# A change to a kernel

A Trainium2 kernel in raw Bass. Each change is traced through the code before it is run; then its result is given, and at the end why.

## The inputs

The reference program's inputs, by name, type and shape:

~~~text
x: float32 [64, 64, 128]
ctx_1024: float32 [64, 64, 128]
L0_attn_w_qkv: float32 [384, 128]
L0_attn_w_out: float32 [128, 128]
L0_xattn_q_w: float32 [128, 128]
L0_xattn_q_b: float32 [128]
L0_xattn_k_w: float32 [128, 128]
L0_xattn_k_b: float32 [128]
L0_xattn_v_w: float32 [128, 128]
L0_xattn_v_b: float32 [128]
L0_xattn_o_w: float32 [128, 128]
L0_xattn_o_b: float32 [128]
L0_ffn_router_w: float32 [128, 8]
L0_ffn_w1: float32 [8, 128, 128]
L0_ffn_w2: float32 [8, 128, 128]
L0_ffn_shared_gate_up: float32 [128, 256]
L0_ffn_shared_down: float32 [128, 128]
L0_ffn_shared_gate_w: float32 [128, 1]
~~~

## The kernel

This version passes the check below. Parts that the changes do not touch are left out, as marked.

~~~python
from contextlib import ExitStack
import numpy as np
import concourse.bass as bass
from concourse import mybir
ALU = mybir.AluOpType
ACT = mybir.ActivationFunctionType
F32 = mybir.dt.float32
F16 = mybir.dt.float16
BF16 = mybir.dt.bfloat16
AX_X = mybir.AxisListType.X
P = 128
D = 128
H, DH, S = 16, 8, 64
TOKENS = 64 * S
TILES = 4
G = TILES * P
NG = TOKENS // G
E = 8
PAIRS = H // 2
# ... lines 20 to 23 left out
W_SCALE = 256.0
# ... lines 25 to 27 left out
W_GATE, W_UP = W_1 + E, W_1 + E + 1
W_2 = W_UP + 1
W_DOWN = W_2 + E
W_OA = W_DOWN + 1
W_OB = W_OA + 4
NW = W_OB + 4
NW16 = W_UP + 1
# ... lines 35 to 43 stand in the diff
        def sb(name, shape, dt=F32):
            return ctx.enter_context(nc.sbuf_tensor(name, shape, dt))
        def sem(name):
            return ctx.enter_context(nc.semaphore(name))
        w = sb("w", [P, NW, D])
# ... lines 49 to 55 stand in the diff
        masks = sb("masks", [P, 4, S], BF16)
        den_ones = sb("den_ones", [P, 8, 32])
# ... lines 58 to 61 left out
        seg = sb("seg", [P, TILES, E])
        xt = sb("xt", [P, G])
        ct = sb("ct", [P, G])
        xn = sb("xn", [P, TILES, D])
        xt16, ct16 = sb("xt16", [P, 2, G], F16), sb("ct16", [P, 2, G], F16)
# ... lines 67 to 71 left out
        v_block = {a: sb("v_block" + a, [P, TILES, PAIRS, 32]) for a in "AB"}
# ... lines 73 to 85 left out
        mean_var = sb("mean_var", [P, TILES, 2])
        rstd = sb("rstd", [P, TILES])
        veps = sb("veps", [P, TILES])
        eps = sb("eps", [P, TILES])
        x1 = sb("x1", [P, TILES, D])
        x1b = sb("x1b", [P, TILES, D])
# ... lines 92 to 94 left out
        x3 = sb("x3", [P, TILES, D])
        logit = sb("logit", [P, TILES, E + 1])
        top = sb("top", [P, TILES, 8])
        small = [sb(f"small{k}", [P, TILES, E]) for k in range(6)]
        col = [sb(f"col{k}", [P, TILES]) for k in range(4)]
        gate = sb("gate", [P, TILES, E + 1])
        act_h = sb("act_h", [P, 2, G])
        sh_h = sb("sh_h", [P, G])
        moe_sum = sb("moe_sum", [P, TILES, D])
        bank = [ctx.enter_context(nc.psum_tensor(f"bank{i}", [P, 512], F32)) for i in range(BANKS)]
        scratch = {a: nc.dram_tensor("split_" + a, [4, P, G], F16).ap() for a in "AB"}
        score_bank, t_bank = bank[0:2], bank[2:4]
        ctx_bank, y_bank, den_bank, side_bank = bank[4], bank[5], bank[6], bank[7]
        expert_bank = bank[4:6]
        def per_attention(name):
# ... lines 110 to 119 stand in the diff
        xt_in, ct_in, xn_in, stored = sem("xt_in"), sem("ct_in"), sem("xn_in"), sem("stored")
        q_written, k_written = per_attention("q_written"), per_attention("k_written")
        v_written, v_placed = per_attention("v_written"), per_attention("v_placed")
# ... lines 123 to 125 left out
        roped_ready, rope_sum_ready = sem("roped_ready"), sem("rope_sum_ready")
# ... lines 127 to 131 left out
        ctx_written, ctx_kept = per_attention("ctx_written"), per_attention("ctx_kept")
# ... lines 133 to 138 left out
        res_ready, rstd_ready, normed = ({a: sem(name + a) for a in norms}
                                         for name in ("res_ready", "rstd_ready", "normed"))
        stats_ready, var_ready = ({a: sem(name + a) for a in norms} for name in ("stats_ready", "var_ready"))
        veps_ready = {a: sem("veps_ready" + a) for a in norms}
        biased = sem("biased")
        logits_written, logit_ready, exp_ready = sem("logits_written"), sem("logit_ready"), sem("exp_ready")
# ... lines 145 to 151 stand in the diff
            step(0, a=True, b=False, c=False, nxt=True)
            step(1, a=True, b=True, c=False, nxt=True)
            with eng.Fori(2, NG - 1) as n:
                step(n, a=True, b=True, c=True, nxt=True)
            step(NG - 1, a=True, b=True, c=True, nxt=False)
            step(NG, a=False, b=True, c=True, nxt=False)
            step(NG + 1, a=False, b=False, c=True, nxt=False)
        @block.sync
        def _(sp):
            sp.dma_start(xt[:], x_t[0]).then_inc(first_in, 16)
            sp.dma_start(w[:, 0:W_QB], weights[:, 0:W_QB]).then_inc(first_in, 16)
            sp.dma_start(ident[:], c_ident).then_inc(first_in, 16)
# ... lines 164 to 170 stand in the diff
                sp.dma_start(xn[:], x[0]).then_inc(xn_in, 16)
            def expert_loads():
                sp.dma_start(rw[:], router).then_inc(experts_in, 16)
                sp.dma_start(w[:, W_1:W_OA], weights[:, W_1:W_OA]).then_inc(experts_in, 16)
            def carry(n):
                if not isinstance(n, int):
                    sp.sem_inc(carried, 1)
            def stack_rows(a, part):
                base, order, rows, done = ((0, (0, 0, 1), q_rows, scores_stacked) if part == "q" else
                                           (2, (0, 1, 0), k_rows, t_stacked))
                for s, hl in enumerate(order):
                    src = scratch[a][base + hl].rearrange("(g r) t -> r g t", g=4)
                    sp.dma_start(rows[a][32 * s:32 * s + 32], src).then_inc(done[a], 16)
            def stack_blocks(a, part):
                base, order, blocks, done = ((0, (0, 0, 1), q_block, t_stacked) if part == "q" else
                                             (2, (0, 1, 0), k_block, scores_stacked))
                for s, hl in enumerate(order):
                    src = scratch[a][base + hl].rearrange("(g r) t -> r g t", g=4)
                    for r in range(4):
                        sp.dma_start(blocks[a][32 * s + 8 * r:32 * s + 8 * r + 8, :, r, :],
                                     src[8 * r:8 * r + 8]).then_inc(done[a], 16)
# ... lines 192 to 199 left out
            def step(n, a, b, c, nxt):
# ... lines 201 to 245 left out
                if nxt:
# ... lines 247 to 250 left out
                    carry(n)
                    sp.dma_start(ct[:], ctx_t[n + 1]).then_inc(ct_in, 16)
                if a:
                    sp.wait_ge(split_ready["B"], 2 * n + 2)
                    carry(n)
                    spill("B", "q")
                    sp.wait_ge(spilled["B"], 32 * n + 32)
# ... lines 258 to 263 stand in the diff
            spill("A", "k")
            sp.wait_ge(zeroed["A"], ZERO_FILLS)
# ... lines 266 to 268 left out
            other_loads()
            stack_rows("A", "k")
# ... lines 271 to 277 stand in the diff
            pool.memset(half_neg[:], -0.5).then_inc(pool_const, 1)
            pool.memset(eps[:], EPS).then_inc(pool_const, 1)
            pool.memset(seg[:], 1.0).then_inc(pool_const, 1)
            pool.wait_ge(pool_const, 3)
            pool.memset(seg[:, :, 0:1], 0.0).then_inc(pool_const, 1)
# ... lines 283 to 289 stand in the diff
                    .then_inc(rope_sum_ready, 1)
                pool.wait_ge(rope_sum_ready, 2 * n + k)
                pool.wait_ge(hi_ready["B"], 2 * n + k)
                pool.tensor_tensor(split[part + "B"][:, 1, :], rope_sum[:], split[part + "B"][:, 0, :],
                                   ALU.subtract).then_inc(split_ready["B"], 1)
            def inverse_root(n, j):
                pool.wait_ge(var_ready[j], 4 * n + 4)
# ... lines 297 to 305 stand in the diff
                if nxt:
                    pool.wait_ge(xt_hi, n + 2)
                    pool.tensor_tensor(xt16[:, 1, :], xt[:], xt16[:, 0, :], ALU.subtract).then_inc(xt_split, 1)
                if a:
                    pool.wait_ge(ct_hi, n + 1)
                    pool.tensor_tensor(ct16[:, 1, :], ct[:], ct16[:, 0, :], ALU.subtract).then_inc(ct_split, 1)
                if not b and not c:
                    pool.wait_ge(loaded, 16 * N_LOADS)
# ... lines 314 to 319 left out
                    pool.wait_ge(res_ready["B"], m + 1)
                if a:
# ... lines 322 to 333 stand in the diff
                pe.matmul(dst, weights16[:, 0, slot, :], moving16[:, 0, :], start=True, stop=False)
                pe.matmul(dst, weights16[:, 0, slot, :], moving16[:, 1, :], start=False, stop=False)
                return pe.matmul(dst, weights16[:, 1, slot, :], moving16[:, 0, :], start=False, stop=True)
            def project(slot, moving):
                return three_products(side_bank[:, :], w16, slot, moving)
            def project_rows(dst, source16, moving16):
                width = moving16[0].shape[-1]
                for t in range(TILES):
# ... lines 342 to 345 left out
                    mm = pe.matmul(out, source16[:, 1, tokens], moving16[0], start=False, stop=True)
# ... lines 347 to 349 left out
            def turn(dst, source):
                for t in range(TILES):
                    mm = pe.transpose(dst[:, t * P:(t + 1) * P], source(t), ident[:])
                return mm
            def half_scores(dst, t, half, a, rows, blocks, mask):
# ... lines 355 to 359 left out
                for gg in range(2):
                    g = 2 * half + gg
                    for b in range(2):
                        lo = t * P + 64 * b
                        mm = pe.matmul(dst[64 * b:64 * b + 64, gg * 256:gg * 256 + 256],
# ... lines 365 to 373 left out
            def turn_maxima(n, a):
                pe.wait_ge(max_ready[a], 8 * n + 8)
                for t in range(TILES):
                    mm = pe.transpose(side_bank[0:H, t * P:(t + 1) * P], neg_max[a][:, t, :], ident[:])
# ... lines 378 to 405 left out
            def spread_sums(n, a, u):
# ... lines 407 to 410 left out
                for k in range(4):
                    for part in (inv_hi, inv_lo):
                        mm = pe.matmul(y_bank[:, k * P:(k + 1) * P], spread[:, 4 * u + k, :], part[:],
                                       start=(part is inv_hi), stop=(part is inv_lo))
                mm.then_inc(spread_written[a], 1)
            def out_project(n, a, slot):
                pe.wait_ge(ctx_s_ready[a], 2 * n + 2)
                for t in range(TILES):
                    for i in range(2):
                        for b in range(2):
                            mm = pe.matmul(y_bank[64 * b:64 * b + 64, t * P:(t + 1) * P],
# ... lines 422 to 424 left out
            def expert(n, e):
                if e < E:
                    pe.wait_ge(silu_ready, (E + 1) * n + e + 1)
                    source = act_h[:, e % 2, :]
                else:
                    pe.wait_ge(sh_ready, n + 1)
                    source = sh_h[:]
                if e == 0:
                    pe.wait_ge(ctx_kept["B"], 2 * n + 2)
                elif e == 1:
                    pe.wait_ge(res_ready["B"], n + 1)
                elif e < 6:
                    pe.wait_ge(expert_added, (E + 1) * n + e - 1)
                elif e < 8:
                    pe.wait_ge(expert_added, (E + 1) * n + e)
                out_bank = expert_bank[e % 2 if e < 7 else e - 7]
                for t in range(TILES):
                    mm = pe.matmul(out_bank[:, t * P:(t + 1) * P], source[:, t * P:(t + 1) * P],
                                   w[:, W_2 + e, :], start=True, stop=True)
                mm.then_inc(expert_written, 1)
            def hidden(n, e):
                if e >= 2:
                    pe.wait_ge(silu_ready, (E + 1) * n + e - 1)
                three_products(t_bank[e % 2][:, :], w16, W_1 + e, x2t16).then_inc(h_written, 1)
            def up(n):
                pe.wait_ge(silu_ready, (E + 1) * n + E)
                three_products(t_bank[1][:, :], w16, W_UP, x2t16).then_inc(up_written, 1)
            def step(n, a, b, c, nxt):
                m, k = n - 1, n - 2
# ... lines 454 to 465 stand in the diff
                        pe.wait_ge(max_ready["A"], 8 * n + 8)
                    scores(m, "B", 0)
                if nxt:
# ... lines 469 to 477 stand in the diff
                    expert(k, 2)
                    hidden(k, 4)
                if nxt:
                    pe.wait_ge(split_ready["A"], 2 * n + 3)
                    project(W_KA, xt16).then_inc(k_written["A"], 1)
# ... lines 483 to 499 left out
                if a:
                    pe.wait_ge(t_stacked["A"], STACK * n + STACK)
                    if c:
                        pe.wait_ge(silu_ready, (E + 1) * k + 6)
# ... lines 504 to 521 left out
                if b:
                    if a:
                        pe.wait_ge(probs_ready["A"], 8 * n + 8)
                    elif c:
                        pe.wait_ge(expert_added, (E + 1) * k + 6)
# ... lines 527 to 532 left out
                if b:
                    t_scores(m, "B", 1)
                    if a:
                        pe.wait_ge(ctx_kept["A"], 2 * n + 2)
                        pe.wait_ge(inv_step["A"], 2 * n + 1)
                    context(m, "B", 0)
# ... lines 539 to 544 stand in the diff
                    context(m, "B", 1)
                if a:
# ... lines 547 to 554 left out
                if a:
                    pe.wait_ge(roped_ready, 4 * n + 2)
                    project_v(W_VB, ct16).then_inc(v_written["B"], 1)
                if c:
                    if b:
# ... lines 560 to 565 stand in the diff
                    spread_sums(m, "B", 0)
                if a:
# ... lines 568 to 576 stand in the diff
                    pe.wait_ge(v_placed["B"], 2 * n + 2)
# ... lines 578 to 584 stand in the diff
                        pe.wait_ge(max_ready["B"], 8 * m + 8)
                    else:
                        pe.wait_ge(max_ready["A"], 8 * n + 8)
                    scores(n + 1, "A", 0)
                if a:
                    pe.wait_ge(roped_ready, 4 * n + 3)
# ... lines 591 to 598 stand in the diff
                    expert(k, 7)
                if nxt:
                    scores(n + 1, "A", 2)
                if c:
                    if b:
                        pe.wait_ge(res_ready["B"], m + 1)
                    expert(k, 8)
                if nxt:
                    pe.wait_ge(roped_ready, 4 * n + 4)
                    project_v(W_VA, xt16).then_inc(v_written["A"], 1)
                if b:
                    pe.wait_ge(normed["B"], m + 1)
# ... lines 611 to 613 left out
                if b:
# ... lines 615 to 617 left out
                    project_rows(den_bank, x2t16, (rw16[:, 0, :], rw16[:, 1, :])).then_inc(logits_written, 1)
                if c:
                    pe.wait_ge(expert_added, (E + 1) * k + E + 1)
# ... lines 621 to 623 left out
            project(W_QA, xt16).then_inc(q_written["A"], 1)
            pe.wait_ge(split_ready["A"], 1)
            project(W_KA, xt16).then_inc(k_written["A"], 1)
            pe.wait_ge(split_ready["A"], 2)
            project_v(W_VA, xt16).then_inc(v_written["A"], 1)
            pe.wait_ge(v_placed["A"], 2)
            pe.wait_ge(zeroed["A"], ZERO_FILLS)
            pe.wait_ge(scores_stacked["A"], STACK)
            for t in range(TILES):
                scores(0, "A", t)
            turn_maxima(0, "A")
# ... lines 635 to 646 stand in the diff
                for half in range(2):
                    act.wait_ge(t_written[a], 8 * n + 2 * t + half + 1)
                    act.activation(probs[:, t % 2, half * 512:half * 512 + 512], t_bank[half][:, :],
                                   ACT.Exp, scale=SCALE).then_inc(probs_ready[a], 1)
            def keep_context(n, a, u):
                act.wait_ge(ctx_written[a], 2 * n + u + 1)
                act.copy(ctx_raw[a][:, 2 * u:2 * u + 2, :].rearrange("p t c -> p (t c)"), ctx_bank[:, :])\
                   .then_inc(ctx_kept[a], 1)
            def load_table(function):
                act.activation(warm[:], half_neg[:, 0:1], function).then_inc(warm_written, 1)
            def silu(n, e):
                act.wait_ge(h_written, (E + 1) * n + e + 1)
                if e >= 2:
                    act.wait_ge(expert_written, (E + 1) * n + e - 1)
                act.activation(act_h[:, e % 2, :], t_bank[e % 2][:, :], ACT.Silu,
                               scale=1 / W_SCALE).then_inc(silu_ready, 1)
            def step(n, a, b, c, nxt):
                m, k = n - 1, n - 2
                if nxt:
                    act.wait_ge(v_written["A"], n + 1)
                    if not isinstance(n, int):
                        act.sem_inc(carried_act, 1)
                    act.dma_start(xt[:], x_t[n + 1]).then_inc(xt_in, 16)
                if c:
                    silu(k, 0)
                if a:
                    act.wait_ge(max_turned["A"], n + 1)
                    maxima("A")
                if nxt:
                    act.wait_ge(xt_in, 16 * n + 16)
                    act.copy(xt16[:, 0, :], xt[:]).then_inc(xt_hi, 1)
                if c:
                    silu(k, 1)
                if nxt:
                    act.wait_ge(spilled["A"], 32 * n + 32)
                    act.wait_ge(q_written["A"], n + 2)
                    hi_part("q")
                if c:
                    silu(k, 2)
                    silu(k, 3)
                if a:
                    act.wait_ge(ct_in, 16 * n + 16)
                    if b:
                        act.wait_ge(v_written["B"], n)
                    act.copy(ct16[:, 0, :], ct[:]).then_inc(ct_hi, 1)
                if nxt:
                    act.wait_ge(k_written["A"], n + 2)
                    hi_part("k")
                if c:
                    silu(k, 4)
                    silu(k, 5)
# ... lines 698 to 702 left out
                    exps(n, "A", 0)
                    exps(n, "A", 1)
                    act.wait_ge(probs_used["A"], 4 * n + 1)
                    exps(n, "A", 2)
                    keep_context(n, "A", 0)
                    act.wait_ge(probs_used["A"], 4 * n + 2)
                    exps(n, "A", 3)
# ... lines 710 to 712 left out
                    exps(m, "B", 0)
# ... lines 714 to 718 left out
                    exps(m, "B", 1)
                if b:
                    act.wait_ge(probs_used["B"], 4 * m + 1)
                    exps(m, "B", 2)
                if a:
# ... lines 724 to 726 left out
                    act.copy(split["kB"][:, 0, :], rope_sum[:]).then_inc(hi_ready["B"], 1)
                if b:
                    keep_context(m, "B", 0)
                    act.wait_ge(probs_used["B"], 4 * m + 2)
                    exps(m, "B", 3)
                    if c:
                        load_table(ACT.Silu)
                    keep_context(m, "B", 1)
                if c:
                    silu(k, 6)
                    silu(k, 7)
# ... lines 738 to 755 stand in the diff
            act.wait_ge(first_in, 48)
            weight_hi(W_QA, W_QB)
            act.copy(xt16[:, 0, :], xt[:]).then_inc(xt_hi, 1)
            act.wait_ge(q_written["A"], 1)
# ... lines 760 to 765 stand in the diff
            weight_hi(W_1, NW16)
            act.activation(rw16[:, 0, :], rw[:], ACT.Copy, scale=W_SCALE).then_inc(w_hi_ready, 1)
            steps(step, act)
        @block.vector
        def _(dve):
            def lo_part(part):
                buf = split[part + "A"]
# ... lines 773 to 796 stand in the diff
                    dve.wait_ge(scores_written[a], 8 * n + 2 * t + half + 1)
                    dve.tensor_reduce(
                        neg_max[a][:, t, :].rearrange("p (r g) -> p g r", r=4)[:, 2 * half:2 * half + 2, :],
                        score_bank[half][:, :].rearrange("p (g r k) -> p g r k", g=2, k=S),
                        AX_X, ALU.max, negate=True).then_inc(max_ready[a], 1)
            def inverse_sums(n, a):
                dve.wait_ge(probs_used[a], 4 * n + 4)
                dve.reciprocal(inv_den[:], den_bank[:, 0:P]).then_inc(inv_step[a], 1)
                dve.wait_ge(inv_step[a], 2 * n + 1)
                dve.tensor_tensor(inv_own[:], inv_den[:], own_head[:], ALU.mult).then_inc(inv_step[a], 1)
# ... lines 807 to 809 left out
                dve.tensor_tensor(inv_lo[:], inv_own[:], inv_hi[:], ALU.subtract).then_inc(inv_ready[a], 1)
            def normalise(n, a, u):
                tiles = slice(2 * u, 2 * u + 2)
                dve.wait_ge(ctx_kept[a], 2 * n + u + 1)
                dve.wait_ge(spread_written[a], 2 * n + u + 1)
                dve.tensor_tensor(ctx_n[:, tiles].rearrange("p t i r q -> p (t i r q)"), y_bank[:, :],
                                  ctx_raw[a][:, tiles, :].rearrange("p t c -> p (t c)"),
                                  ALU.mult).then_inc(ctx_n_ready[a], 1)
                dve.wait_ge(ctx_n_ready[a], 2 * n + u + 1)
                dve.tensor_tensor(ctx_s[:, tiles], ctx_n[:, tiles, :, 0, :], ctx_n[:, tiles, :, 1, :],
                                  ALU.add).then_inc(ctx_s_ready[a], 1)
            def statistics(n, j, source):
                for t in range(TILES):
                    dve.bn_stats(stats[:, t, :], source[:, t, :]).then_inc(stats_ready[j], 1)
                dve.wait_ge(stats_ready[j], 4 * n + 4)
                if not isinstance(n, int):
                    dve.sem_inc(carried, 1)
                for t in range(TILES):
                    dve.bn_aggr(mean_var[:, t, :], stats[:, t, :]).then_inc(var_ready[j], 1)
            def normed_rows(n, j, source, dst):
                dve.wait_ge(rstd_ready[j], n + 1)
                for t in range(TILES):
                    ins = dve.tensor_scalar(dst[:, t, :], source[:, t, :], mean_var[:, t, 0:1],
                                            rstd[:, t:t + 1], ALU.subtract, ALU.mult)
                ins.then_inc(normed[j], 1)
            def add_residual(n, j, residual):
                dve.wait_ge(y_written[j], n + 1)
                dve.tensor_tensor(res[:].rearrange("p t d -> p (t d)"), y_bank[:, :],
                                  residual[:].rearrange("p t d -> p (t d)"), ALU.add)\
                   .then_inc(res_ready[j], 1)
                dve.wait_ge(res_ready[j], n + 1)
# ... lines 841 to 880 stand in the diff
                dve.wait_ge(up_written, n + 1)
                dve.scalar_tensor_tensor(out=sh_h[:], in0=t_bank[1][:, :], scalar=1 / W_SCALE,
                                         in1=act_h[:, E % 2, :], op0=ALU.mult, op1=ALU.mult)\
                   .then_inc(sh_ready, 1)
            def add_expert(n, e):
                if e > 0:
                    dve.wait_ge(expert_added, (E + 1) * n + e)
                dve.wait_ge(expert_written, (E + 1) * n + e + 1)
                before = x2 if e == 0 else moe_sum
                for t in range(TILES):
                    ins = dve.scalar_tensor_tensor(
                        out=moe_sum[:, t, :], in0=expert_bank[e % 2 if e < 7 else e - 7][:, t * P:(t + 1) * P],
                        scalar=gate[:, t, e:e + 1], in1=before[:, t, :], op0=ALU.mult, op1=ALU.add)
                ins.then_inc(expert_added, 1)
            def step(n, a, b, c, nxt):
# ... lines 896 to 933 left out
                if a:
                    normed_rows(n, "A", res, x1)
                if b:
# ... lines 937 to 957 stand in the diff
                    shared_hidden(k)
                if b:
                    dve.wait_ge(biased, m + 1)
                    add_residual(m, "B", x1b)
                if c:
                    add_expert(k, 7)
                if b:
                    normed_rows(m, "B", res, x2)
                if nxt:
# ... lines 967 to 986 stand in the diff
                                         in1=w16[:, 0, first:last, :], op0=ALU.mult, op1=ALU.subtract)\
                   .then_inc(w_split, 1)
            def turned_lo(n, a, source, dst):
                dve.wait_ge(x_hi[a], n + 1)
                dve.tensor_tensor(dst[:, 1, :], source[:, :], dst[:, 0, :], ALU.subtract)\
                   .then_inc(xt_ready[a], 1)
            def zero_fills(a):
                dve.memset(q_rows[a][96:128], 0.0).then_inc(zeroed[a], 1)
                dve.memset(k_rows[a][96:128], 1.0).then_inc(zeroed[a], 1)
                dve.memset(v_block[a][:], 0.0).then_inc(zeroed[a], 1)
            dve.memset(k_block["A"][:], 0.0).then_inc(zeroed["A"], 1)
# ... lines 998 to 1000 left out
            lo_part("q")
# ... lines 1002 to 1010 stand in the diff
            for t in range(TILES):
# ... lines 1012 to 1017 stand in the diff
            dve.wait_ge(w_hi_ready, 4)
            weight_lo(W_1, NW16)
            dve.scalar_tensor_tensor(out=rw16[:, 1, :], in0=rw[:], scalar=W_SCALE, in1=rw16[:, 0, :],
                                     op0=ALU.mult, op1=ALU.subtract).then_inc(w_split, 1)
            steps(step, dve)
def constants():
    half = DH // 2
# ... lines 1025 to 1027 left out
    rope = np.concatenate([np.tile(np.concatenate([cos, cos]), (H, 1)),
                           np.tile(np.concatenate([-sin, sin]), (H, 1))], axis=1)
    rope = rope / np.float32(W_SCALE)
    masks = np.zeros((P, 4, S), np.float32)
# ... lines 1032 to 1034 left out
    den_ones = np.zeros((P, TILES, 2, 2, TILES, 2, 2), np.float32)
# ... lines 1036 to 1046 left out
    return dict(rope=rope, c_ident=np.eye(P, dtype=np.float32),
                c_masks=masks.astype(mybir.dt.np(BF16)), c_den_ones=den_ones.reshape(P, 8, 32),
                c_spread=spread.reshape(P, 8, P), c_own_head=own_head.reshape(P, P))
def kernel(**inputs):
# ... lines 1051 to 1057 left out
    def out_slices(m):
# ... lines 1059 to 1062 left out
        return slots.reshape(4, P, D)
    q_w, k_w, v_w = a["L0_xattn_q_w"], a["L0_xattn_k_w"], a["L0_xattn_v_w"]
    gate_up = a["L0_ffn_shared_gate_up"]
    slots = [a["L0_attn_w_qkv"][i * D:(i + 1) * D].T for i in range(3)]
    slots += [q_w.T, swap_halves(q_w).T, k_w.T, swap_halves(k_w).T, v_w.T]
    slots += [*a["L0_ffn_w1"], gate_up[:, :D], gate_up[:, D:], *a["L0_ffn_w2"], a["L0_ffn_shared_down"]]
# ... lines 1069 to 1081 stand in the diff
           for k, v in arrays.items()}
    out = nc.dram_tensor("out", (NG, P, TILES, D), F32, kind="ExternalOutput").ap()
    decoder_layer(nc, out=out, **aps)
    result = run_bass_kernel_spmd(nc, [{"in_" + k: v for k, v in arrays.items()}], core_ids=[0])
    got = result.results[0]["out"]
    return np.ascontiguousarray(got.transpose(0, 2, 1, 3)).reshape(S, S, D)
~~~

## The check

Each version is built for the chip and then run in the instruction-level simulator with its race detector on. The run must end, and the outputs must be finite and agree with the reference within bounds. A version can fail by a data race, a semaphore race, a deadlock, NaN or inf, wrong values, a read of memory that it has not written, or a refusal by the build. The simulator fills memory that was never written with NaN and refuses most reads of bytes that still belong to an earlier tile. The race detector takes semaphore waits and drains, with what follows from them, as order. Queue order serves between TensorE's matmuls and transposes, except in the row-tile case below; on another engine it does not order a compute instruction's write after an earlier compute instruction's read, whatever the distance. It also counts as data races, when nothing orders them, two engines on one PSUM bank and 32-partition quadrant, reads included; two matmuls from different row tiles of one tiling mode into one bank and quadrant; and two Pool instructions in which different Q7 cores both read or both write the same 16 partitions, the cores being counted from each operand's start partition. A wait on an engine's compute instruction covers its earlier compute instructions. Most reads of SBUF or PSUM bytes last written under another tensor's name are refused, padding included.

## Change 1, to the kernel above

~~~diff
--- before.py
+++ after.py
@@ -35,9 +35,9 @@
 ROUTER = 16
 ROWS, BLOCKS = 16 * 3, 16 * 12
 STACK = ROWS + BLOCKS
-N_LOADS = 8
+N_LOADS = 9
 ZERO_FILLS = 5
-def decoder_layer(nc, x, x_t, ctx_t, weights, router, row_consts, biases, c_ident, c_masks,
+def decoder_layer(nc, x, x_t, ctx_t, weights, router, row_consts, v_biases, biases, c_ident, c_masks,
                   c_den_ones, c_spread, c_own_head, out):
     ctx = ExitStack()
     with ctx:
@@ -49,7 +49,9 @@
         w16 = sb("w16", [P, 2, NW16, D], F16)
         rw = sb("rw", [P, E + 1])
         rw16 = sb("rw16", [P, 2, E + 1], F16)
-        rows3 = sb("rows3", [P, 3, D])
+        rows3 = sb("rows3", [P, 2, D])
+        v_bias = sb("v_bias", [P, 2, P])
+        out_bias = sb("out_bias", [P, 1, D])
         bias = sb("bias", [P, 4])
         bias_s = sb("bias_s", [P, 4])
         ident = sb("ident", [P, P])
@@ -110,10 +112,11 @@
             return {a: sem(name + a) for a in "AB"}
         loaded, pool_const = sem("weights_loaded"), sem("pool_const")
         zeroed = per_attention("zeroed")
-        carried, carried_act = sem("waits_carried"), sem("waits_carried_act")
+        carried, carried_act, carried_pool = (sem("waits_carried" + e) for e in ("", "_act", "_pool"))
         warm_written = sem("warm_written")
         w_hi_ready, w_split = sem("w_hi_ready"), sem("w_split")
-        bias_scaled = sem("bias_scaled")
+        bias_scaled, v_bias_projected, out_bias_ready = (sem("bias_scaled"), sem("v_bias_projected"),
+                                                         sem("out_bias_ready"))
         xt_hi, xt_split, ct_hi, ct_split = sem("xt_hi"), sem("xt_split"), sem("ct_hi"), sem("ct_split")
         x_hi = per_attention("x_hi")
         first_in, experts_in = sem("first_in"), sem("experts_in")
@@ -145,7 +148,6 @@
         router_step, gates_ready = sem("router_step"), sem("gates_ready")
         h_written, silu_ready = sem("h_written"), sem("silu_ready")
         up_written, sh_ready = sem("up_written"), sem("sh_ready")
-        x3_free = sem("x3_free")
         expert_written, expert_added = sem("expert_written"), sem("expert_added")
         block = ctx.enter_context(nc.Block())
         def steps(step, eng):
@@ -164,7 +166,7 @@
             def other_loads():
                 sp.dma_start(w[:, W_QB:W_1], weights[:, W_QB:W_1]).then_inc(loaded, 16)
                 sp.dma_start(w[:, W_OA:NW], weights[:, W_OA:NW]).then_inc(loaded, 16)
-                for dst, src in ((rows3, row_consts), (bias, biases), (masks, c_masks), (den_ones, c_den_ones),
+                for dst, src in ((rows3, row_consts), (v_bias, v_biases), (bias, biases), (masks, c_masks), (den_ones, c_den_ones),
                                  (spread, c_spread), (own_head, c_own_head)):
                     sp.dma_start(dst[:], src).then_inc(loaded, 16)
                 sp.dma_start(ct[:], ctx_t[0]).then_inc(ct_in, 16)
@@ -258,6 +260,10 @@
                     carry(n)
                     stack_rows("B", "q")
                     stack_blocks("B", "q")
+                if c:
+                    sp.wait_ge(normed["C"], n - 1)
+                    carry(n)
+                    sp.dma_start(out[n - 2], x3[:]).then_inc(stored, 16)
             sp.wait_ge(split_ready["A"], 1)
             spill("A", "q")
             sp.wait_ge(split_ready["A"], 2)
@@ -271,7 +277,9 @@
             stack_blocks("A", "q")
             expert_loads()
             sp.wait_ge(zeroed["B"], ZERO_FILLS)
+            sp.sem_inc(stored, 16)
             steps(step, sp)
+            sp.wait_ge(stored, 16 * NG + 16)
         @block.gpsimd
         def _(pool):
             pool.memset(q_block["A"][:], 0.0).then_inc(zeroed["A"], 1)
@@ -283,7 +291,6 @@
             pool.wait_ge(xt_hi, 1)
             pool.tensor_tensor(xt16[:, 1, :], xt[:], xt16[:, 0, :], ALU.subtract).then_inc(xt_split, 1)
             pool.memset(q_block["B"][:], 0.0).then_inc(zeroed["B"], 1)
-            pool.sem_inc(x3_free, 1)
             def rope_sum_and_lo(n, part, k):
                 pool.wait_ge(roped_ready, 4 * n + 2 * k)
                 pool.tensor_tensor(rope_sum[:], roped[:, 0, :], roped[:, 1, :], ALU.add)\
@@ -297,9 +304,18 @@
                 pool.tensor_tensor(veps[:], mean_var[:, :, 1], eps[:], ALU.add).then_inc(veps_ready[j], 1)
                 pool.wait_ge(veps_ready[j], n + 1)
                 pool.tensor_tensor(rstd[:], veps[:], half_neg[:], ALU.pow).then_inc(rstd_ready[j], 1)
+            def normed_group(n):
+                pool.wait_ge(rstd_ready["C"], n + 1)
+                if not isinstance(n, int):
+                    pool.sem_inc(carried_pool, 1)
+                for t in range(TILES):
+                    ins = pool.tensor_scalar(x3[:, t, :], moe_sum[:, t, :], mean_var[:, t, 0:1],
+                                             rstd[:, t:t + 1], ALU.subtract, ALU.mult)
+                ins.then_inc(normed["C"], 1)
             def bias_residual(n):
+                pool.wait_ge(out_bias_ready, 1)
                 pool.wait_ge(normed["A"], n + 1)
-                pool.tensor_tensor(x1b[:], x1[:], rows3[:, 1:2, :].to_broadcast([P, TILES, D]), ALU.add)\
+                pool.tensor_tensor(x1b[:], x1[:], out_bias[:].to_broadcast([P, TILES, D]), ALU.add)\
                     .then_inc(biased, 1)
             def step(n, a, b, c, nxt):
                 m, k = n - 1, n - 2
@@ -322,12 +338,11 @@
                     bias_residual(n)
                 if c:
                     inverse_root(k, "C")
-                    pool.wait_ge(normed["C"], k + 1)
-                    pool.dma_start(out[k], x3[:]).then_inc(stored, 16)
                     pool.wait_ge(stored, 16 * k + 16)
-                    pool.sem_inc(x3_free, 1)
+                    if not isinstance(n, int):
+                        pool.sem_inc(carried_pool, 1)
+                    normed_group(k)
             steps(step, pool)
-            pool.wait_ge(stored, 16 * NG)
         @block.tensor
         def _(pe):
             def three_products(dst, weights16, slot, moving16):
@@ -454,12 +469,14 @@
                 if c:
                     hidden(k, 0)
                     hidden(k, 1)
+                if c:
+                    expert(k, 0)
+                    hidden(k, 2)
+                    expert(k, 1)
+                    hidden(k, 3)
                 if a and b:
                     pe.wait_ge(v_placed["A"], 2 * n + 2)
                     turn_maxima(n, "A")
-                if c:
-                    expert(k, 0)
-                    hidden(k, 2)
                 if b:
                     pe.wait_ge(scores_stacked["B"], STACK * m + STACK)
                     if a:
@@ -469,9 +486,6 @@
                     pe.wait_ge(xt_split, n + 2)
                     pe.wait_ge(max_t_ready["A"], n + 1)
                     project(W_QA, xt16).then_inc(q_written["A"], 1)
-                if c:
-                    expert(k, 1)
-                    hidden(k, 3)
                 if b:
                     scores(m, "B", 1)
                 if c:
@@ -539,6 +553,8 @@
                 if a:
                     if c:
                         pe.wait_ge(expert_added, (E + 1) * k + 6)
+                    if not b:
+                        pe.wait_ge(out_bias_ready, 1)
                     spread_sums(n, "A", 0)
                 if b:
                     t_scores(m, "B", 2)
@@ -560,6 +576,9 @@
                         pe.wait_ge(probs_ready["B"], 8 * m + 8)
                     hidden(k, 6)
                     hidden(k, 7)
+                    if b:
+                        pe.wait_ge(ctx_kept["B"], 2 * m + 2)
+                    expert(k, 6)
                 if b:
                     if a:
                         pe.wait_ge(res_ready["A"], n + 1)
@@ -568,9 +587,7 @@
                     pe.wait_ge(normed["A"], n + 1)
                     turn(den_bank, lambda t: x1[:, t, :]).then_inc(x_turned["A"], 1)
                 if c:
-                    if b:
-                        pe.wait_ge(ctx_kept["B"], 2 * m + 2)
-                    expert(k, 6)
+                    hidden(k, 8)
                 if b:
                     spread_sums(m, "B", 1)
                 if a:
@@ -578,7 +595,7 @@
                     pe.wait_ge(xt_ready["A"], n + 1)
                     project(W_QB, x1t16).then_inc(q_written["B"], 1)
                 if c:
-                    hidden(k, 8)
+                    up(k)
                 if nxt:
                     pe.wait_ge(scores_stacked["A"], STACK * n + 2 * STACK)
                     if b:
@@ -591,8 +608,6 @@
                     project(W_QBR, x1t16).then_inc(q_written["B"], 1)
                 if nxt:
                     scores(n + 1, "A", 1)
-                if c:
-                    up(k)
                 if b:
                     out_project(m, "B", W_OB)
                 if c:
@@ -635,12 +650,22 @@
             pe.wait_ge(zeroed["B"], ZERO_FILLS)
             pe.wait_ge(w_split, 2)
             pe.wait_ge(loaded, 16 * N_LOADS)
+            for i in range(2):
+                mm = pe.matmul(y_bank[:, 0:D], v_bias[:, i, :], w[:, W_OB + 2 * i, :],
+                               start=(i == 0), stop=(i == 1))
+            mm.then_inc(v_bias_projected, 1)
             steps(step, pe)
         @block.scalar
         def _(act):
             def hi_part(part):
                 act.activation(split[part + "A"][:, 0, :], side_bank[:, :], ACT.Copy, scale=1 / W_SCALE)\
                    .then_inc(hi_ready["A"], 1)
+            def place_v(a):
+                for b in range(2):
+                    act.activation(v_block[a][64 * b:64 * b + 64, :, :, 16 * b:16 * b + 16],
+                                   side_bank[64 * b:64 * b + 64, :].rearrange("p (t c d) -> p t c d",
+                                                                              t=TILES, d=16),
+                                   ACT.Copy, scale=1 / W_SCALE).then_inc(v_placed[a], 1)
             def maxima(a):
                 act.copy(neg_max_t[a][:], side_bank[0:H, :]).then_inc(max_t_ready[a], 1)
             def exps(n, a, t):
@@ -738,18 +763,26 @@
                 if a:
                     act.wait_ge(x_turned["A"], n + 1)
                     act.copy(x1t16[:, 0, :], den_bank[:, :]).then_inc(x_hi["A"], 1)
+                    act.wait_ge(v_written["B"], n + 1)
+                    place_v("B")
                 if c:
                     silu(k, 8)
                 if a:
                     act.wait_ge(rope_sum_ready, 2 * n + 2)
                     act.copy(split["qB"][:, 0, :], rope_sum[:]).then_inc(hi_ready["B"], 1)
                 if b:
+                    load_table(ACT.Exp)
                     act.wait_ge(x_turned["B"], m + 1)
                     act.copy(x2t16[:, 0, :], t_bank[0][:, :]).then_inc(x_hi["B"], 1)
+                if nxt:
+                    act.wait_ge(v_written["A"], n + 2)
+                    place_v("A")
+                if b:
                     act.wait_ge(logit_ready, m + 1)
                     act.activation(small[0][:], small[1][:], ACT.Exp).then_inc(exp_ready, 1)
                     act.activation(col[0][:].unsqueeze(2), logit[:, :, E:E + 1], ACT.Exp, scale=-1.0)\
                        .then_inc(exp_ready, 1)
+                    load_table(ACT.Silu)
             def weight_hi(first, last):
                 act.activation(w16[:, 0, first:last, :], w[:, first:last, :], ACT.Copy, scale=W_SCALE)\
                    .then_inc(w_hi_ready, 1)
@@ -760,6 +793,9 @@
             hi_part("q")
             act.wait_ge(k_written["A"], 1)
             hi_part("k")
+            act.wait_ge(zeroed["A"], ZERO_FILLS)
+            act.wait_ge(v_written["A"], 1)
+            place_v("A")
             act.wait_ge(loaded, 16 * N_LOADS)
             weight_hi(W_QB, W_1)
             act.wait_ge(experts_in, 32)
@@ -773,24 +809,12 @@
                 dve.scalar_tensor_tensor(out=buf[:, 1, :], in0=side_bank[:, :], scalar=1 / W_SCALE,
                                          in1=buf[:, 0, :], op0=ALU.mult, op1=ALU.subtract)\
                    .then_inc(split_ready["A"], 1)
-            def place_v(a):
-                for b in range(2):
-                    dst = v_block[a][64 * b:64 * b + 64, :, :, 16 * b:16 * b + 16]
-                    src = side_bank[64 * b:64 * b + 64, :].rearrange("p (t c d) -> p t c d", t=TILES, d=16)
-                    if a == "A":
-                        dve.tensor_scalar(dst, src, 1 / W_SCALE, None, ALU.mult).then_inc(v_placed[a], 1)
-                    else:
-                        bv = rows3[64 * b:64 * b + 64, 0, :].rearrange("p (c d) -> p c d", d=16)
-                        for t in range(TILES):
-                            ins = dve.scalar_tensor_tensor(out=dst[:, t], in0=src[:, t], scalar=1 / W_SCALE,
-                                                           in1=bv, op0=ALU.mult, op1=ALU.add)
-                        ins.then_inc(v_placed[a], 1)
             def rotate(s, col_b):
                 dve.scalar_tensor_tensor(
                     out=roped[:, s, :].rearrange("p (b s) -> p b s", s=S),
                     in0=side_bank[:, :].rearrange("p (b s) -> p b s", s=S),
                     scalar=bias_s[:, col_b:col_b + 1],
-                    in1=rows3[:, 2:3, S * s:S * s + S].to_broadcast([P, G // S, S]),
+                    in1=rows3[:, 1:2, S * s:S * s + S].to_broadcast([P, G // S, S]),
                     op0=ALU.add, op1=ALU.mult).then_inc(roped_ready, 1)
             def maxima(n, a, t):
                 for half in range(2):
@@ -841,40 +865,43 @@
                 statistics(n, j, res)
             def bc(a):
                 return a.to_broadcast([P, TILES, E])
-            def router_gates(n):
-                done = [0]
-                def chain(ins):
-                    done[0] += 1
-                    ins.then_inc(router_step, 1)
-                    dve.wait_ge(router_step, ROUTER * n + done[0])
+            done = [0]
+            def chain(n, ins):
+                done[0] += 1
+                ins.then_inc(router_step, 1)
+                dve.wait_ge(router_step, ROUTER * n + done[0])
+            def router_logits(n):
+                done[0] = 0
                 dve.wait_ge(logits_written, n + 1)
-                chain(dve.tensor_scalar(logit[:].rearrange("p t e -> p (t e)"),
-                                        den_bank[:, 0:TILES * (E + 1)], 1 / W_SCALE, None, ALU.mult))
+                chain(n, dve.tensor_scalar(logit[:].rearrange("p t e -> p (t e)"),
+                                           den_bank[:, 0:TILES * (E + 1)], 1 / W_SCALE, None, ALU.mult))
                 if not isinstance(n, int):
                     dve.sem_inc(carried, 1)
                 for t in range(TILES):
                     last = dve.max(top[:, t, :], logit[:, t, 0:E])
-                chain(last)
+                chain(n, last)
+                lg, first = logit[:, :, 0:E], top[:, :, 0:1]
+                dve.tensor_tensor(small[1][:], lg, bc(first), ALU.subtract).then_inc(logit_ready, 1)
+            def router_gates(n):
                 lg, first, second = logit[:, :, 0:E], top[:, :, 0:1], top[:, :, 1:2]
-                dve.tensor_tensor(small[1][:], lg, bc(first), ALU.subtract).then_inc(logit_ready, 1)
-                chain(dve.tensor_tensor(small[2][:], lg, bc(second), ALU.is_gt))
-                chain(dve.tensor_tensor(small[3][:], lg, bc(second), ALU.is_equal))
-                chain(dve.tensor_tensor_scan(small[4][:].rearrange("p t e -> p (t e)"),
-                                             seg[:].rearrange("p t e -> p (t e)"),
-                                             small[3][:].rearrange("p t e -> p (t e)"), 0.0,
-                                             ALU.mult, ALU.add))
-                chain(dve.tensor_tensor(col[1][:].unsqueeze(2), first, second, ALU.is_gt))
-                chain(dve.tensor_scalar(col[1][:], col[1][:], -1.0, 2.0, ALU.mult, ALU.add))
-                chain(dve.tensor_tensor(small[4][:], small[4][:], bc(col[1][:].unsqueeze(2)), ALU.is_le))
-                chain(dve.tensor_tensor(small[4][:], small[4][:], small[3][:], ALU.mult))
-                chain(dve.tensor_tensor(small[4][:], small[4][:], small[2][:], ALU.add))
+                chain(n, dve.tensor_tensor(small[2][:], lg, bc(second), ALU.is_gt))
+                chain(n, dve.tensor_tensor(small[3][:], lg, bc(second), ALU.is_equal))
+                chain(n, dve.tensor_tensor_scan(small[4][:].rearrange("p t e -> p (t e)"),
+                                                seg[:].rearrange("p t e -> p (t e)"),
+                                                small[3][:].rearrange("p t e -> p (t e)"), 0.0,
+                                                ALU.mult, ALU.add))
+                chain(n, dve.tensor_tensor(col[1][:].unsqueeze(2), first, second, ALU.is_gt))
+                chain(n, dve.tensor_scalar(col[1][:], col[1][:], -1.0, 2.0, ALU.mult, ALU.add))
+                chain(n, dve.tensor_tensor(small[4][:], small[4][:], bc(col[1][:].unsqueeze(2)), ALU.is_le))
+                chain(n, dve.tensor_tensor(small[4][:], small[4][:], small[3][:], ALU.mult))
+                chain(n, dve.tensor_tensor(small[4][:], small[4][:], small[2][:], ALU.add))
                 dve.wait_ge(exp_ready, 2 * n + 2)
-                chain(dve.tensor_reduce(col[2][:], small[0][:], AX_X, ALU.add))
-                chain(dve.reciprocal(col[2][:], col[2][:]))
-                chain(dve.tensor_tensor(small[4][:], small[4][:], small[0][:], ALU.mult))
-                chain(dve.tensor_tensor(gate[:, :, 0:E], small[4][:], bc(col[2][:].unsqueeze(2)), ALU.mult))
-                chain(dve.tensor_scalar(col[3][:], col[0][:], 1.0, None, ALU.add))
-                chain(dve.reciprocal(gate[:, :, E:E + 1], col[3][:].unsqueeze(2)))
+                chain(n, dve.tensor_reduce(col[2][:], small[0][:], AX_X, ALU.add))
+                chain(n, dve.reciprocal(col[2][:], col[2][:]))
+                chain(n, dve.tensor_tensor(small[4][:], small[4][:], small[0][:], ALU.mult))
+                chain(n, dve.tensor_tensor(gate[:, :, 0:E], small[4][:], bc(col[2][:].unsqueeze(2)), ALU.mult))
+                chain(n, dve.tensor_scalar(col[3][:], col[0][:], 1.0, None, ALU.add))
+                chain(n, dve.reciprocal(gate[:, :, E:E + 1], col[3][:].unsqueeze(2)))
                 assert done[0] == ROUTER
             def shared_hidden(n):
                 dve.wait_ge(silu_ready, (E + 1) * n + E + 1)
@@ -937,21 +964,19 @@
                     normalise(m, "B", 0)
                 if a:
                     turned_lo(n, "A", den_bank, x1t16)
-                    dve.wait_ge(v_written["B"], n + 1)
-                    place_v("B")
                 if b:
                     normalise(m, "B", 1)
                 if a:
                     dve.wait_ge(rope_sum_ready, 2 * n + 1)
                     dve.wait_ge(q_written["B"], 2 * n + 1)
                     rotate(0, 0)
-                if c:
-                    add_expert(k, 6)
                 if nxt:
                     maxima(n + 1, "A", 0)
                 if a:
                     dve.wait_ge(q_written["B"], 2 * n + 2)
                     rotate(1, 1)
+                if c:
+                    add_expert(k, 6)
                 if nxt:
                     maxima(n + 1, "A", 1)
                 if c:
@@ -967,20 +992,17 @@
                     maxima(n + 1, "A", 2)
                 if b:
                     turned_lo(m, "B", t_bank[0], x2t16)
+                    router_logits(m)
                 if c:
                     add_expert(k, 8)
-                if nxt:
-                    dve.wait_ge(v_written["A"], n + 2)
-                    place_v("A")
+                if c:
+                    dve.wait_ge(expert_added, (E + 1) * k + E + 1)
+                    statistics(k, "C", moe_sum)
+                if b:
+                    router_gates(m)
+                if nxt:
                     maxima(n + 1, "A", 3)
-                if b:
-                    router_gates(m)
-                if c:
-                    dve.wait_ge(expert_added, (E + 1) * k + E + 1)
-                    dve.wait_ge(x3_free, k + 1)
-                    statistics(k, "C", moe_sum)
-                if c:
-                    normed_rows(k, "C", moe_sum, x3)
+                if c:
                     dve.wait_ge(normed["C"], k + 1)
             def weight_lo(first, last):
                 dve.scalar_tensor_tensor(out=w16[:, 1, first:last, :], in0=w[:, first:last, :], scalar=W_SCALE,
@@ -1002,9 +1024,6 @@
             dve.wait_ge(hi_ready["A"], 2)
             lo_part("k")
             zero_fills("A")
-            dve.wait_ge(zeroed["A"], ZERO_FILLS)
-            dve.wait_ge(v_written["A"], 1)
-            place_v("A")
             dve.memset(k_block["B"][:], 0.0).then_inc(zeroed["B"], 1)
             zero_fills("B")
             dve.wait_ge(pool_const, 4)
@@ -1012,6 +1031,9 @@
                 maxima(0, "A", t)
             dve.wait_ge(loaded, 16 * N_LOADS)
             dve.tensor_scalar(bias_s[:], bias[:], W_SCALE, None, ALU.mult).then_inc(bias_scaled, 1)
+            dve.wait_ge(v_bias_projected, 1)
+            dve.tensor_tensor(out_bias[:, 0, :], y_bank[:, 0:D], rows3[:, 0, :], ALU.add)\
+               .then_inc(out_bias_ready, 1)
             dve.wait_ge(bias_scaled, 1)
             dve.wait_ge(w_hi_ready, 2)
             weight_lo(W_QB, W_1)
@@ -1069,13 +1091,14 @@
     slots += [*out_slices(a["L0_attn_w_out"]), *out_slices(a["L0_xattn_o_w"])]
     consts = constants()
     q_b, k_b = a["L0_xattn_q_b"].reshape(D, 1), a["L0_xattn_k_b"].reshape(D, 1)
-    row_consts = np.stack([np.broadcast_to(a["L0_xattn_v_b"], (P, D)), np.broadcast_to(a["L0_xattn_o_b"], (P, D)),
-                           consts.pop("rope")], axis=1)
+    row_consts = np.stack([np.broadcast_to(a["L0_xattn_o_b"], (P, D)), consts.pop("rope")], axis=1)
+    v_b = np.zeros((4, 2, 2, DH, 2, P), np.float32)
+    v_b[:, 0] = a["L0_xattn_v_b"].reshape(2, 4, 2, DH).transpose(1, 2, 3, 0)[..., None]
     arrays = dict(
         x=np.ascontiguousarray(x.transpose(0, 2, 1, 3)), x_t=group_t(a["x"]), ctx_t=group_t(a["ctx_1024"]),
         weights=np.ascontiguousarray(np.stack(slots, axis=1)),
         router=np.concatenate([a["L0_ffn_router_w"], a["L0_ffn_shared_gate_w"]], axis=1),
-        row_consts=row_consts,
+        row_consts=row_consts, v_biases=v_b.reshape(P, 2, P),
         biases=np.concatenate([q_b, swap_halves(q_b), k_b, swap_halves(k_b)], axis=1), **consts)
     nc = bacc.Bacc("TRN2", target_bir_lowering=False, num_devices=1)
     aps = {k: nc.dram_tensor("in_" + k, v.shape, mybir.dt.from_np(v.dtype), kind="ExternalInput").ap()
~~~

### Trace

1. Hunks in order.
   - `N_LOADS` goes from 8 to 9, and `v_biases` is added.
   - `rows3` shrinks to two rows. `v_bias` [P,2,P] and `out_bias` [P,1,D] are new.
   - Semaphores `carried_pool`, `v_bias_projected` and `out_bias_ready` are new; `x3_free` is removed.
   - SP gains the load of `v_bias`, the output store at the end of a step, `sem_inc(stored, 16)` and the final wait.
   - Pool gains `normed_group` (moe_sum to x3), `bias_residual` reads `out_bias`, and the store leaves Pool.
   - PE: experts 0, 1 and 6, `hidden` 2, 3 and 8, and `up` move. A wait on `out_bias_ready` is added in step 0. A preamble matmul pair into `y_bank` is added.
   - ACT: `place_v` moves here from DVE, and table loads are added.
   - DVE: `place_v` and `normed_rows(k,"C")` go, the router is split in two, and `out_bias` is formed in the preamble.
   - Host: `row_consts` loses the V bias, and `v_b` is built.

2. Does the count of 9 agree? `other_loads` issues two weight pieces, then `rows3`, `v_bias`, `bias`, `masks`, `den_ones`, `spread` and `own_head`. That is 2 + 7 = 9, each adding 16 to `loaded`, so `16 * N_LOADS` is 144 and covers all of them.

3. Row indices. `rows3[:,0]` now holds the output bias and `rows3[:,1]` the rope table. `rotate` reads `rows3[:, 1:2, ...]`, and the out_bias add reads `rows3[:, 0, :]`. Both match `np.stack` of two [P,128] arrays.

4. Is the new store protocol sound? SP adds 16 before its steps. Pool's `wait_ge(stored, 16*k+16)` is met for k=0 by that increment alone. For k=1 it needs 32, which is store 0. Store k is issued after `wait_ge(normed["C"], n - 1)`, which is k+1, and this follows Pool's wait for 16k+16, so only one store is in flight. The last wait is 16·NG+16, which is the first increment plus NG stores. `x3` is rewritten only after the previous store has landed. This closes.

5. Could SP's new wait at the end of step n stall PE? `normed["C"]` of k needs `rstd_ready["C"]`, then DVE's `statistics(k,"C")` in step n, then expert 8 of step n. The PE waits seen for SP work in that step, such as `scores_stacked["A"]` at STACK·n+2·STACK, are for DMAs that the printed SP step shape places before the new block. Part of the SP step is left out. No printed cycle.

6. ACT's first `place_v("A")`. It waits `zeroed["A"]` at `ZERO_FILLS` and `v_written["A"]` at 1. DVE reaches `zero_fills("A")` after `hi_ready["A"]` 2, which ACT has already raised with `hi_part("k")`. PE raises `v_written["A"]` after `split_ready["A"]` 2, from DVE's `lo_part("k")`. No cycle. ScalarE may read PSUM and write SBUF. The two calls cover partitions 0-63 and 64-127.

7. The bias matmul: are its operands written? `v_bias` and `w[:, W_OB + 2*i, :]` arrive under `loaded`, and PE waits 144 first. The group is `start` on i=0 and `stop` on i=1, into `y_bank[:, 0:128]`, inside one bank. The DVE add has one PSUM input, which the Trainium skill allows. Whether the row order of `v_b` fits `out_slices` rests on left-out lines.

8. Later write of `y_bank`: `spread_sums(0,"A",0)` in step 0 waits `out_bias_ready` 1 under `if not b`. DVE's read of the bank is therefore over. This closes, provided `out_bias_ready` is ever raised.

9. Is it raised? PE's preamble, after `turn_maxima(0, "A")`, runs in this order:
   - `pe.wait_ge(zeroed["B"], ZERO_FILLS)`
   - `pe.wait_ge(w_split, 2)`
   - `pe.wait_ge(loaded, 16 * N_LOADS)`
   - the two matmuls, then `mm.then_inc(v_bias_projected, 1)`

   DVE's preamble, after `maxima(0, "A", t)`, runs in this order:
   - `dve.wait_ge(loaded, 16 * N_LOADS)`
   - `bias_s`
   - `dve.wait_ge(v_bias_projected, 1)`
   - `out_bias`, `then_inc(out_bias_ready, 1)`
   - `wait_ge(bias_scaled, 1)` and `wait_ge(w_hi_ready, 2)`
   - `weight_lo(W_QB, W_1)`, which increments `w_split`

   So PE needs `w_split` at 2 before it raises `v_bias_projected`, and DVE needs `v_bias_projected` before this `weight_lo`.

10. Which increments make `w_split` 2? The printed ones on DVE are `weight_lo(W_QB, W_1)`, `weight_lo(W_1, NW16)` and the `rw16` low part, all after the new wait. The first range, `W_QA` to `W_QB`, is needed by PE's preamble `project(W_QA, xt16)`. Its low part must be made earlier, among the three left-out lines before `lo_part("q")`. That gives 1.

    Could that place give 2? ACT makes the high parts in four pieces: `weight_hi(W_QA, W_QB)`, `weight_hi(W_QB, W_1)`, `weight_hi(W_1, NW16)` and `rw16`. DVE's waits on `w_hi_ready` at 2 and 4 pair with the later low pieces, so one piece remains for the early place. The value 2 in PE's wait is then the first two pieces, which the step's B projections read. Left-out lines could change this only by an extra increment with no piece of weights to go with it.

11. Run by hand. DVE raises `w_split` to 1, finishes the zero fills, and takes the maxima of tiles 0 to 3. PE turns the maxima, passes `zeroed["B"]`, and stops at `w_split` 2 with the value at 1. DVE passes `loaded` at 144, issues `bias_s`, and stops at `v_bias_projected` 1 with the value at 0. ACT still raises `w_hi_ready` to 2 and on to 4, but nothing consumes it. Neither PE nor DVE can move. In the earlier version DVE went from `bias_s` to `weight_lo(W_QB, W_1)` with no wait on PE here.

12. Remaining places. In the router, `done` is reset in `router_logits` and carried into `router_gates`. The chained operations number 2 + 14 = 16 = `ROUTER`, so the assertion holds. The `small[1]` subtraction is outside the chain as before.

13. `expert(k, 6)` now precedes `spread_sums(m,"B",1)`. It writes `expert_bank[0]`, which is `ctx_bank`, after `ctx_kept["B"]` at 2m+2, so context B has been copied out. `up(k)` follows `hidden(k, 8)` and waits `silu_ready` at 9k+8 for `t_bank[1]`. No fault appears before the stall, since the steps are never entered on PE or DVE.

14. Weighing: the store protocol, the router split and the operands of the new matmul close. The cycle in steps 9 to 11 does not depend on the schedule: PE waits for `w_split` 2 ahead of the bias product, and DVE waits for the bias product ahead of the second `weight_lo`. It is met in the preamble, before any step or output store. The forecast is a deadlock.

Verdict before the run: it deadlocks (chance of passing: 3 in 100).

### Result

The version deadlocked.

~~~text
DeadlockException: Deadlock detected!
simulate(): machine quiescent with 14 timeline(s) still parked — deadlock:
  Core 0: DVE waits for PE, PE waits for DVE.
  The program has branches, so an instruction said to be still to come may never run.
  Core 0: DVE is stuck at I-3744 (TensorTensor, kernel.py:1035): v_bias_projected (Sem111) is 0 and must be >= 1. PE I-773 (Matmult, kernel.py:654) would add 1, but comes 2 instructions after I-771, where PE is stuck.
  Core 0: PE is stuck at I-771 (EventSemaphore, just before kernel
~~~

## Trying a fix

Step 9 found it: `v_bias_projected` stays 0 of 1 because PE parks at I-771, `w_split` 2, which DVE I-3744 precedes. The message is cut at I-771. Likewise `expert(k, 1)` needs `silu(k, 1)`, which ACT issues after `max_turned["A"]`, likely raised by the later `turn_maxima`.

~~~diff
--- before.py
+++ after.py
@@ -649,5 +649,4 @@
             turn_maxima(0, "A")
             pe.wait_ge(zeroed["B"], ZERO_FILLS)
-            pe.wait_ge(w_split, 2)
             pe.wait_ge(loaded, 16 * N_LOADS)
             for i in range(2):
@@ -655,4 +654,5 @@
                                start=(i == 0), stop=(i == 1))
             mm.then_inc(v_bias_projected, 1)
+            pe.wait_ge(w_split, 2)
             steps(step, pe)
         @block.scalar
@@ -695,4 +695,5 @@
                 if c:
                     silu(k, 0)
+                    silu(k, 1)
                 if a:
                     act.wait_ge(max_turned["A"], n + 1)
@@ -701,6 +702,4 @@
                     act.wait_ge(xt_in, 16 * n + 16)
                     act.copy(xt16[:, 0, :], xt[:]).then_inc(xt_hi, 1)
-                if c:
-                    silu(k, 1)
                 if nxt:
                     act.wait_ge(spilled["A"], 32 * n + 32)
~~~

The bias product needs only `loaded`, so DVE gets its `v_bias_projected` and then raises `w_split` to 2. `silu(k, 1)` needs only `hidden(k, 1)`, issued before both moved experts, so PE reaches `turn_maxima`. The order and counts of `silu_ready` stay as they were. The risks are left-out waits, a third cycle in the steps, and the row order of `v_b`, none of which the first run reached. A pass is more likely than not. Chance of passing: 80 in 100.

The patched version passed the check.

The run confirms that the patched version ends with right values; it was not run on a chip. It tested both mends together, so the mend of `silu(k, 1)` is not proven alone, and that `turn_maxima` raises `max_turned` was a guess at left-out lines. The patch cures the fault and keeps the whole change. It gives up having `maxima("A")` ahead of `silu(k, 1)`. The printed lines show no further place to mend.

## Why change 1 failed

The rule comes from the code: each engine takes its own stream in order, so a wait holds back all later work on that engine, including an increment that another engine needs before it can satisfy that wait. Before the change DVE had no wait on PE between `bias_s` and `weight_lo(W_QB, W_1)`, so the same PE wait was harmless. The moved wait still guards the steps. A chip would hang too, since these are real semaphore waits.

The same rule decides the second cycle, which no run showed. At n = 2 PE would wait in `expert(k, 1)` for `silu_ready` 2, while ACT waited for `max_turned["A"]` 3 ahead of `silu(k, 1)`; the increment of `max_turned` is likely in `turn_maxima`, on left-out lines. The original kernel had `expert(k, 1)` after `turn_maxima`.

The trace in hindsight. The forecast was right. Step 9 decided it by listing both preambles in order, and steps 10 and 11 ran the counts. Steps 10 and 11 rested on left-out lines for `w_split` standing at 1; the reported stall supports that inference. Step 5 rested on the unseen part of SP's step, and step 7 on `out_slices`; the deadlock comes before the steps and settles neither, but the patched version keeps both unchanged and passed.

The trace missed the likely second deadlock. Step 13 looked at `expert(k, 6)` and `up(k)` but did not test the moved `expert(k, 1)` and `hidden(k, 3)`, which both wait for `silu_ready` 9k+2, against ACT's order. Step 13 is also wrong about what moved: `expert(k, 6)` stood ahead of `spread_sums(m, "B", 1)` before the change too, and what is new is that it stands ahead of `spread_sums(m, "B", 0)`.

To carry over. When a preamble gains a product on one engine and a consumer wait on another, list what each engine must pass before its increment and look for a cycle. When matmuls move ahead of a transpose, compare the new order with the order of waits on the engine that feeds them.
